# Causal ALiBi self-attention followed by a routed eight-expert feed-forward layer

A Trainium2 kernel in raw Bass, and a series of changes to it. Each change is traced through the code, then its result is given.

SP loads constants and 512-token chunks of `x`; DVE and Pool normalise them, PE projects them, and queries and keys go to DRAM as three bf16 parts each. Attention runs over 16 groups of four heads: PE computes exponent scores for group `n` and plain scores for the row maxima of group `n + 1`, ScalarE takes exponentials into three `probs` slots, and `values` accumulates in bank 6 with one 32-partition quadrant per head. Tokens are then projected, normalised and sent to expert lists in DRAM. The last phase walks 39 tiles of 128 tokens in three slots: Pool gathers rows, PE, ScalarE and DVE run one expert's feed-forward, and Pool scatters the result. Each engine runs its own program, and counted semaphores order every buffer between them.

## The inputs

The reference program's inputs, by name, type and shape:

~~~text
L0_attn_x: float32 [4, 1024, 256]
L0_attn_q_w: float32 [256, 256]
L0_attn_k_w: float32 [256, 256]
L0_attn_v_w: float32 [256, 256]
L0_attn_o_w: float32 [256, 256]
L0_ffn_centroids: float32 [8, 256]
L0_ffn_ln_g: float32 [8, 256]
L0_ffn_ln_b: float32 [8, 256]
L0_ffn_w1: float32 [8, 256, 1024]
L0_ffn_b1: float32 [8, 1024]
L0_ffn_w2: float32 [8, 1024, 256]
L0_ffn_b2: float32 [8, 256]
~~~

## The kernel

This version passes the check below. Parts that the changes do not touch are left out, as marked.

~~~python
from contextlib import ExitStack
import concourse.bass as bass
from concourse import mybir
P = 128
B, L, D = 4, 1024, 256
H, HD = 16, 16
G = 4
HG = H // G
NG = B * G
KT = L // P
HALF = L // 2
F, E = 1024, 8
DC, FC = D // P, F // P
TOK = B * L
T = TOK // P
CH = TOK // HALF
TC = HALF // P
TILES = T + E - 1
LIST = TOK
LISTS = E * LIST + E * P
NO_TOKEN = 1 << 20
PK = 2 * D + 1
EPS = 1e-5
TABS = E * (FC + 3 * DC)
LOW = -3.0e38
UNROLL = 3
KS, KE = 99, 102
QPART = (0, 0, 0, 1, 1, 2)
KPART = (0, 1, 2, 0, 1, 0)
ALU = mybir.AluOpType
ACT = mybir.ActivationFunctionType
F32, BF16, I32 = mybir.dt.float32, mybir.dt.bfloat16, mybir.dt.int32
AX = mybir.AxisListType.X
STEPS = [(0, k) for k in range(4)] + [(1, k) for k in range(8)]
NS = len(STEPS)
CHUNKS = [(3, 0), (1, 0), (2, 0), (0, 0),
          (6, 1), (5, 1), (7, 0), (7, 1), (6, 0), (5, 0), (4, 0), (4, 1)]
def first_col(s):
    half, kt = STEPS[s]
    return max(kt * P - half * HALF, 0)
def chunk_cols(s):
    t, c = CHUNKS[s]
    return min(HALF, (t + 1) * P - c * HALF)
def on_diagonal(s):
    half, kt = STEPS[s]
    return kt // 4 == half
DIAG = [s for s in range(NS) if on_diagonal(s)]
def layer_kernel(nc, x, wq, wk, wv, wo, cent, ln_g, ln_b, w1, b1, w2, b2,
                 ident, identh, before, later, mask, alibi, tokens, consts, out):
    ctx = ExitStack()
    def sb(name, shape, dt):
        return ctx.enter_context(nc.sbuf_tensor(name, shape, dt))
    def sem(name):
        return ctx.enter_context(nc.semaphore(name))
    with ctx:
        qk_dram = nc.dram_tensor("qk_parts", [2, 3, B * D, L], BF16).ap()
        pk_dram = nc.dram_tensor("packed_tokens", [TOK, PK], F32).ap()
        list_dram = nc.dram_tensor("expert_lists", [LISTS, 1], I32).ap()
        identF = sb("identF", [P, P], F32)
        identB = sb("identB", [P, P], BF16)
        beforeB = sb("beforeB", [P, P], BF16)
# ... lines 62 to 95 left out
        ARENA = 43 * 1024
        arena = sb("arena", [P, ARENA], F32)
        def carve(at, shape, dt=F32):
            n = 1
            for d in shape:
                n *= d
            cols = n if dt == F32 else n // 2
            assert at + cols <= ARENA, (at, cols)
            v = arena[:, at:at + cols]
            if dt != F32:
                v = v.bitcast(dt)
            if len(shape) == 2:
                v = v.rearrange("p (a b) -> p a b", a=shape[0])
            elif len(shape) == 3:
                v = v.rearrange("p (a b c) -> p a b c", a=shape[0], b=shape[1])
            return v, at + cols
# ... lines 112 to 142 left out
        pks, c0 = carve(a1, [2, TC, PK])
        w2s, d0 = carve(w2_at, [E, FC * D])
        gat, d0 = carve(d0, [UNROLL, PK])
        eT, d0 = carve(d0, [UNROLL, DC, P])
        hs, d0 = carve(d0, [F])
        hT, d0 = carve(d0, [FC, P])
        yo, d0 = carve(d0, [UNROLL, 2 * D])
        ps = ctx.enter_context(nc.psum_tensor("ps", [P, 8, HALF], F32))
        CONSTS = 16
        const_in = sem("const_in")
        apart = sem("apart")
        fill = sem("fill")
        ones_s = sem("ones_s")
        pool_chain = sem("pool_chain")
        tab_ready, tab_sb = sem("tab_ready"), sem("tab_sb")
        lists_clear = sem("lists_clear")
        x_got = [sem(f"x_got{f}") for f in range(2)]
        stats = sem("stats")
        var_s = sem("var_s")
        rstd_s = sem("rstd_s")
        xn_s = sem("xn_s")
        xt_ready = sem("xt_ready")
        xt_sb = sem("xt_sb")
# ... lines 166 to 230 left out
        AUG_DMAS = 2 * len(QPART) + 1
        def after(eng, s, value):
            if not (isinstance(value, int) and value <= 0):
                eng.wait_ge(s, value)
        def wait_apart(eng, s, value):
            after(eng, s, value)
            if not isinstance(value, int):
                eng.sem_inc(apart, 1)
        def chunks_of(eng, body):
            body(0, 0, False)
            body(0, 1, False)
            with eng.Fori(1, B - 1) as b:
                body(b, 0, False)
                body(b, 1, False)
            body(B - 1, 0, False)
            body(B - 1, 1, True)
        def groups_of(eng, body):
            body(0, 0)
            with eng.Fori(0, 4) as it:
                for i in range(UNROLL):
                    body(it * UNROLL + (1 + i), (1 + i) % UNROLL, rounds=it + 2 if i == 2 else it + 1)
            for n in range(NG - 3, NG):
                body(n, n % UNROLL)
        def tiles_of(eng, body):
            for u in range(UNROLL):
                body(u, u, 0)
            with eng.Fori(1, TILES // UNROLL - 1) as it:
                for u in range(UNROLL):
                    body(it * UNROLL + u, u, it)
            for u in range(UNROLL):
                body(TILES - UNROLL + u, u, TILES // UNROLL - 1)
        block = ctx.enter_context(nc.Block())
        @block.sync
        def _(sp):
            def load_x(b, f):
                src = x_rows[bass.ds(b * L + f * HALF, HALF), :].rearrange("(t p) d -> p t d", p=P)
                sp.dma_start(x_in[:, f], src).then_inc(x_got[f], 16)
            load_x(0, 0)
            sp.dma_start(identF[:, :], ident).then_inc(const_in, 16)
            for i, w in enumerate((wq, wk, wv)):
                sp.dma_start(wqkv[:, i], w.rearrange("(c p) n -> p c n", p=P)).then_inc(const_in, 16)
            load_x(0, 1)
            sp.dma_start(wos[:, :, :], wo.rearrange("(c p) n -> p c n", p=P)).then_inc(const_in, 16)
            sp.dma_start(identB[:, :], identh).then_inc(const_in, 16)
            sp.dma_start(beforeB[:, :], before).then_inc(const_in, 16)
            sp.dma_start(laterB[:, :], later).then_inc(const_in, 16)
            sp.dma_start(maskF[:, :], mask).then_inc(const_in, 16)
            sp.dma_start(tok_id[:, :], tokens).then_inc(const_in, 16)
            sp.dma_start(cst[:, :], consts).then_inc(const_in, 16)
            for at, t in ((0, b1), (E * FC, ln_g), (E * (FC + DC), ln_b), (E * (FC + 2 * DC), cent)):
                rows = t.rearrange("e (c p) -> (e c) p", p=P)
                sp.dma_start(tabs[at:at + rows.shape[0], :], rows).then_inc(const_in, 16)
            b2row = b2.rearrange("(o e) d -> o (e d)", o=1)
            sp.dma_start(b2r[:, :], b2row.broadcast_to([P, E * D])).then_inc(const_in, 16)
            sp.wait_ge(fill, 1)
            sp.dma_start(list_dram.rearrange("(p c) o -> p (c o)", p=P), no_tok[:, :]).then_inc(lists_clear, 16)
            def load_group(n, u):
                for r, (a, c) in enumerate(zip(QPART, KPART)):
                    rows = slice(16 * r, 16 * r + 16)
                    q_src = qk_dram[0, a, bass.ds(n * 64, 64), :]
                    sp.dma_start(q_aug[u][rows], q_src.rearrange("(h d) (f t) -> d f h t", h=HG, f=2)
                                 ).then_inc(aug_in[u], 16)
                    k_src = qk_dram[1, c, bass.ds(n * 64, 64), :]
                    sp.dma_start(k_aug[u][rows], k_src.rearrange("(h d) t -> d h t", h=HG)
                                 ).then_inc(aug_in[u], 16)
                sp.dma_start(k_aug[u][96:99], alibi[bass.ds(n * 3, 3)]).then_inc(aug_in[u], 16)
            def chunk(b, f, last):
                for i in range(4):
                    sp.wait_ge(part3_s, 8 * b + 4 * f + i + 1)
                    dst = qk_dram[i // 2, :, bass.ds(b * D + (i % 2) * P, P), f * HALF:(f + 1) * HALF]
                    sp.dma_start(dst.rearrange("a p t -> p a t"),
                                 parts[:, f, i].rearrange("p (a t) -> p a t", a=3)).then_inc(parts_out[f], 16)
                if not (isinstance(b, int) and b == B - 1):
                    sp.wait_ge(xn_s, 2 * b + f + 1)
                    load_x(b + 1, f)
                if isinstance(b, int) and (b, f) == (0, 1):
                    for g in range(2):
                        sp.wait_ge(parts_out[g], 64)
                    sp.wait_ge(ones_s, 1)
                    load_group(0, 0)
                    load_group(1, 1)
            chunks_of(sp, chunk)
            for f in range(2):
                sp.wait_ge(parts_out[f], 64 * B)
            def put_maxima(n, u, half):
                sp.wait_ge(mt_sb, 2 * n + half + 1)
                for a in range(3):
                    dst = q_aug[u][KS + a:KS + a + 1, half].rearrange("o h (t q) -> o (h t) q", q=P)
                    sp.dma_start(dst, mrows[16 * a:16 * a + 16, half, :]).then_inc(m_in[half], 16)
            def group(n, u, rounds=None):
                put_maxima(n, u, 1)
                if not (isinstance(n, int) and n + 2 >= NG):
                    after(sp, st_ready, n * 24)
                    load_group(n + 2, (u + 2) % UNROLL)
                if not (isinstance(n, int) and n + 1 >= NG):
                    put_maxima(n + 1, (u + 1) % UNROLL, 0)
            put_maxima(0, 0, 0)
            groups_of(sp, group)
            sp.wait_ge(pv_s, NS * NG)
            for f in range(2):
                sp.dma_start(xr[:, f], x_rows[f * HALF:(f + 1) * HALF, :].rearrange("(t p) d -> p t d", p=P)
# ... lines 332 to 344 left out
            for e in range(E):
                if e == 0:
                    sp.wait_ge(aff_ready, CH)
                sp.dma_start(w2s[:, e].rearrange("p (c d) -> p c d", c=FC),
                             w2[e].rearrange("(c p) d -> p c d", p=P)).then_inc(w2_in, 16)
            for f in range(2):
                sp.wait_ge(pk_out[f], 16 * CH // 2)
            sp.sem_inc(packed_done, 1)
            sp.wait_ge(table_s, 1)
            sp.wait_ge(lists_done, 1)
            def load_ids(k, dst, s):
                first = sp.value_load(tile_tab[0:1, 1, bass.ds(k, 1)], min_val=0, max_val=LISTS - P)
                sp.dma_start(dst[:, :], list_dram[bass.ds(first, P), :]).then_inc(s, 16)
            for u in range(UNROLL):
                load_ids(u, ids_g[u], idg_in[u])
            def tile(k, u, it):
                after(sp, out_s[u], 16 * it)
                load_ids(k, ids_s[u], ids_in[u])
                if not (isinstance(k, int) and k + UNROLL >= TILES):
                    sp.wait_ge(gat_in[u], 16 * it + 16)
                    load_ids(k + UNROLL, ids_g[u], idg_in[u])
            tiles_of(sp, tile)
            for u in range(UNROLL):
                sp.wait_ge(out_s[u], 16 * (TILES // UNROLL))
        @block.gpsimd
        def _(pool):
            links = [0]
            def link(ins):
                links[0] += 1
                ins.then_inc(pool_chain, 1)
                pool.wait_ge(pool_chain, links[0])
# ... lines 376 to 383 left out
            def inv_std(f, k, s_stats, s_var, s_rstd):
                wait_apart(pool, s_stats, 2 * k)
                pool.tensor_scalar(var[:, f], mv[:, f, :, 1], EPS, None, ALU.add).then_inc(s_var, 1)
                pool.wait_ge(s_var, k)
                pool.tensor_tensor(rstd[:, f], var[:, f], neg_half[:, :], ALU.pow).then_inc(s_rstd, 1)
            inv_std(0, 1, stats, var_s, rstd_s)
            def chunk(b, f, last):
                if not last:
                    inv_std(1 - f, 2 * b + f + 2, stats, var_s, rstd_s)
                for i in range(4):
                    k = 8 * b + 4 * f + i + 1
                    pool.wait_ge(part2_s, k)
                    pool.tensor_tensor(parts[:, f, i, 2 * HALF:], resid[:, i % 2], parts[:, f, i, HALF:2 * HALF],
                                       ALU.subtract).then_inc(part3_s, 1)
# ... lines 398 to 417 left out
            def group_values(n, u):
                src = va[:, bass.ds(n * KT * 64, KT * 64)].rearrange("p (k h d) -> p k h d", k=KT, h=HG)
                pool.tensor_copy(v_grp[u][:, :, :, 0:HD], src).then_inc(vg_s, 1)
            pool.wait_ge(v_sb, 2 * CH)
            group_values(0, 0)
            maxima_parts(0, 0)
            maxima_parts(0, 1)
            def group(n, u, rounds=None):
                is_last = isinstance(n, int) and n == NG - 1
                for s in range(NS):
                    if s == 1 and not is_last:
                        wait_apart(pool, pv_s, 12 * n)
                        group_values(n + 1, (u + 1) % UNROLL)
                    if s == 5 and not is_last:
                        maxima_parts(n + 1, 0)
                if not is_last:
                    maxima_parts(n + 1, 1)
            groups_of(pool, group)
            def put_ids(j):
                f = j % 2
                pool.wait_ge(slot_s, j + 1)
                for t in range(TC):
                    pool.indirect_dma_start(
                        out=list_dram, out_offset=bass.IndirectOffsetOnAxis(ap=slot[:, f, t:t + 1], axis=0),
                        in_=slot_tok[:, f, t:t + 1], in_offset=None,
                        bounds_check=LISTS - 1, oob_is_err=False).then_inc(ids_out[f], 16)
# ... lines 444 to 459 left out
            def gather(u, rounds):
                wait_apart(pool, idg_in[u], 16 * rounds)
                pool.indirect_dma_start(
                    out=gat[:, u], out_offset=None, in_=pk_dram,
                    in_offset=bass.IndirectOffsetOnAxis(ap=ids_g[u][:, 0:1], axis=0),
                    bounds_check=TOK - 1, oob_is_err=False).then_inc(gat_in[u], 16)
# ... lines 466 to 468 left out
            for u in range(UNROLL):
                gather(u, 1)
            def tile(k, u, it):
                wait_apart(pool, yo_s, k + 1)
                wait_apart(pool, ids_in[u], 16 * it + 16)
                pool.indirect_dma_start(
                    out=out_rows, out_offset=bass.IndirectOffsetOnAxis(ap=ids_s[u][:, 0:1], axis=0),
                    in_=yo[:, u, D:2 * D], in_offset=None,
                    bounds_check=TOK - 1, oob_is_err=False).then_inc(out_s[u], 16)
                if not (isinstance(k, int) and k + UNROLL >= TILES):
                    gather(u, it + 2)
            tiles_of(pool, tile)
        @block.scalar
        def _(act):
            def copy_xt(k, f):
                for c in range(DC):
                    act.wait_ge(xt_ready, 2 * k + c - 1)
                    act.copy(xnT[:, f, c], ps[:, c, :]).then_inc(xt_sb, 1)
# ... lines 487 to 489 left out
            def chunk(b, f, last):
                for i in range(4):
                    act.wait_ge(qk_ready, 8 * b + 4 * f + i + 1)
                    after(act, parts_out[f], 64 * b)
                    act.activation(parts[:, f, i, 0:HALF], ps[:, 2 + i, :], ACT.Copy,
                                   scale=HD ** -0.5 if i < 2 else 1.0).then_inc(part1_s, 1)
                if not last:
                    copy_xt(2 * b + f + 2, 1 - f)
                for w in range(2):
                    act.wait_ge(v_ready, 4 * b + 2 * f + w + 1)
                    dst = va[:, bass.ds(b * G * KT * 64, G * KT * 64)].rearrange("p (g k c) -> p k g c", g=G, k=KT)
                    k0 = 4 * f + 2 * w
                    for k in range(2):
                        last_copy = act.copy(dst[:, k0 + k],
                                             ps[:, 6 + w, k * D:(k + 1) * D].rearrange("p (g c) -> p g c", g=G))
                    last_copy.then_inc(v_sb, 1)
            chunks_of(act, chunk)
            def copy_mt(n, half):
                act.wait_ge(mt_ready, 2 * n + half + 1)
                after(act, m_in[half], 48 * n)
                act.copy(mrows[:, half, :], ps[0:48, 7, 0:P // 2].bitcast(BF16)).then_inc(mt_sb, 1)
            def copy_o(n, half):
                act.wait_ge(pv_s, 12 * n + (12 if half else 4))
                after(act, ot_ready, 2 * n + half - 1)
                act.copy(o_sb[:, half], ps[:, 6, :]).then_inc(o_sb_s, 1)
            def group(n, u, rounds=None):
                static = isinstance(n, int)
                for s in range(NS):
                    c = first_col(s)
                    for p in range(2):
                        act.wait_ge(st_ready, 24 * n + 2 * s + p + 1)
                        if p == 0:
                            after(act, pv_s, 12 * n + s - 2)
                        act.activation(probs[s % 3][:, 2 * p:2 * p + 2, c:], ps[:, 2 * p:2 * p + 2, c:],
                                       ACT.Exp).then_inc(exp_s, 1)
                        if s == 1 and p == 0:
                            copy_mt(n, 1)
                            if not (static and n == 0):
                                copy_o(n - 1, 1)
                        if s == 5 and p == 0:
                            copy_o(n, 0)
                        if s == 7 and p == 0 and not (static and n == NG - 1):
                            copy_mt(n + 1, 0)
            copy_mt(0, 0)
            groups_of(act, group)
            copy_o(NG - 1, 1)
            ao_v = ao.rearrange("p (b g t c) -> p b t g c", b=B, g=G, t=KT)
            def copy_stage(j):
                f = j % 2
                if j >= 2:
                    act.wait_ge(at_ready, j - 1)
                for t in range(TC):
                    last = act.copy(stage[:, f, t].rearrange("p (g c) -> p g c", g=G), ao_v[:, j // 2, 4 * f + t])
                last.then_inc(stage_s, 1)
            def copy_at(j):
                act.wait_ge(at_ready, j + 1)
                for c in range(DC):
                    last = act.copy(aoT[:, j % 2, c], ps[:, c, :])
                last.then_inc(at_sb, 1)
            def copy_yt(j):
                act.wait_ge(yt_ready, j + 1)
                for c in range(DC):
                    last = act.copy(yT[:, j % 2, c], ps[:, 4 + c, :])
                last.then_inc(yt_sb, 1)
            act.wait_ge(ao_s, 2 * NG)
            copy_stage(0)
            copy_at(0)
# ... lines 557 to 566 left out
            def expert_of(k):
                return act.value_load(tile_tab[0:1, 0, bass.ds(k, 1)], min_val=0, max_val=E - 1)
            def hidden(k):
                act.wait_ge(h_ready, 2 * k + 1)
                act.copy(hs[:, 0:HALF], ps[:, 1, :]).then_inc(h_act, 1)
            def tile(k, u, it):
                e = expert_of(k)
                act.wait_ge(gat_in[u], 16 * it + 16)
                act.activation(alph[:, u, 0:1], gat[:, u, 2 * D:2 * D + 1], ACT.Exp, scale=-1.0).then_inc(alph_s, 1)
                act.wait_ge(ht_ready, 2 * k + 1)
                for c in range(4):
                    last = act.activation(hT[:, c], ps[:, 3, c * P:(c + 1) * P], ACT.Relu,
                                          bias=tabT[:, bass.ds(e * FC + c, 1)])
                last.then_inc(ht_act, 1)
                if not (isinstance(k, int) and k == TILES - 1):
                    hidden(k + 1)
# ... lines 583 to 585 left out
        def _(dve):
            def norm_stats(src, f, k, s_stats):
                for t in range(TC):
                    last = dve.bn_stats(st6[:, f, t], src[:, f, t])
                last.then_inc(s_stats, 1)
                wait_apart(dve, s_stats, 2 * k - 1)
                for t in range(TC):
                    last = dve.bn_aggr(mv[:, f, t], st6[:, f, t])
                last.then_inc(s_stats, 1)
            def normalise(dst, src, f, k, s_rstd, s_out):
                dve.wait_ge(s_rstd, k)
                for t in range(TC):
                    last = dve.tensor_scalar(dst(t), src[:, f, t], mv[:, f, t, 0:1], rstd[:, f, t:t + 1],
                                             ALU.subtract, ALU.mult)
                last.then_inc(s_out, 1)
            for u in range(UNROLL):
                dve.memset(q_aug[u][96:KE], 1.0)
                last = dve.memset(k_aug[u][96:KE], 1.0)
            last.then_inc(ones_s, 1)
            def layer_norm(b, f, k):
                dve.wait_ge(x_got[f], 16 * b + 16)
                norm_stats(x_in, f, k, stats)
                normalise(lambda t: xn[:, f, t], x_in, f, k, rstd_s, xn_s)
            layer_norm(0, 0, 1)
            def chunk(b, f, last):
                if not last:
                    layer_norm(b + f, 1 - f, 2 * b + f + 2)
                for i in range(4):
                    k = 8 * b + 4 * f + i + 1
                    p1 = parts[:, f, i, 0:HALF]
                    dve.wait_ge(part1_s, k)
                    after(dve, part3_s, k - 2)
                    dve.scalar_tensor_tensor(out=resid[:, i % 2], in0=ps[:, 2 + i, :],
                                             scalar=HD ** -0.5 if i < 2 else 1.0, in1=p1,
                                             op0=ALU.mult, op1=ALU.subtract).then_inc(resid_s, 1)
                    dve.wait_ge(resid_s, k)
                    dve.tensor_copy(parts[:, f, i, HALF:2 * HALF], resid[:, i % 2]).then_inc(part2_s, 1)
# ... lines 623 to 663 left out
            def group(n, u, rounds=None):
                static = isinstance(n, int)
                for s in range(NS):
                    if not (static and n == NG - 1):
                        step_maxima(n + 1, s)
                    if s == 4 and not (static and n == 0):
                        attention_out(n - 1, 1)
                    if s == 8:
                        attention_out(n, 0)
# ... lines 673 to 675 left out
            def link(ins):
                links[0] += 1
                ins.then_inc(dve_chain, 1)
                dve.wait_ge(dve_chain, links[0])
# ... lines 680 to 759 left out
            dve.tensor_copy(tile_tab[:, 0, 0:TILES], tt[:, 3, 0:TILES])
            dve.tensor_copy(tile_tab[:, 1, 0:TILES], tt[:, 7, 0:TILES]).then_inc(table_s, 1)
            dve.wait_ge(table_s, 1)
            def expert_of(k):
                return dve.value_load(tile_tab[0:1, 0, bass.ds(k, 1)], min_val=0, max_val=E - 1)
            def scale_shift(k, u):
                e = expert_of(k)
                dve.wait_ge(et_ready, k + 1)
                for c in range(DC):
                    last = dve.tensor_scalar(eT[:, u, c], ps[:, 0, c * P:(c + 1) * P],
                                             tabT[:, bass.ds(e * DC + (E * FC + c), 1)],
                                             tabT[:, bass.ds(e * DC + (E * (FC + DC) + c), 1)], ALU.mult, ALU.add)
                last.then_inc(et_sb, 1)
            def hidden(k):
                dve.wait_ge(h_ready, 2 * k + 2)
                dve.tensor_copy(hs[:, HALF:], ps[:, 2, :]).then_inc(h_dve, 1)
            def tile(k, u, it):
                more = not (isinstance(k, int) and k == TILES - 1)
                if more:
                    scale_shift(k + 1, (u + 1) % UNROLL)
                e = expert_of(k)
                dve.wait_ge(ht_ready, 2 * k + 2)
                for c in range(4, FC):
                    last = dve.tensor_scalar(hT[:, c], ps[:, 4, (c - 4) * P:(c - 3) * P],
                                             tabT[:, bass.ds(e * FC + c, 1)], 0.0, ALU.add, ALU.max)
                last.then_inc(ht_dve, 1)
                if more:
                    hidden(k + 1)
                dve.wait_ge(alph_s, k + 1)
                dve.tensor_scalar(alph[:, u, 1:2], alph[:, u, 0:1], 1.0, None, ALU.add).then_inc(y_chain, 1)
                dve.wait_ge(y_chain, 3 * k + 1)
                dve.reciprocal(alph[:, u, 2:3], alph[:, u, 1:2]).then_inc(y_chain, 1)
                dve.wait_ge(ye_ready, k + 1)
                after(dve, out_s[u], 16 * it)
                dve.tensor_tensor(yo[:, u, 0:D], ps[:, 5 + u, 0:D], b2r[:, bass.ds(e * D, D)],
                                  ALU.add).then_inc(y_chain, 1)
                dve.wait_ge(y_chain, 3 * k + 3)
                dve.scalar_tensor_tensor(out=yo[:, u, D:2 * D], in0=yo[:, u, 0:D], scalar=alph[:, u, 2:3],
                                         in1=gat[:, u, D:2 * D], op0=ALU.mult, op1=ALU.add).then_inc(yo_s, 1)
            scale_shift(0, 0)
            hidden(0)
            tiles_of(dve, tile)
        @block.tensor
        def _(pe):
            def transpose(dst, src, rows=P):
                return pe.transpose(dst, src, identF[0:rows, 0:rows])
            pe.wait_ge(const_in, 16 * CONSTS)
            def turn(k, f):
                pe.wait_ge(xn_s, k)
                for c in range(DC):
                    for t in range(TC):
                        last = transpose(ps[:, c, t * P:(t + 1) * P], xn[:, f, t, c * P:(c + 1) * P])
                    last.then_inc(xt_ready, 1)
            turn(1, 0)
            transpose(ps[:, 6, 0:TABS], tabs[0:TABS, :], TABS).then_inc(tab_ready, 1)
            pe.wait_ge(tab_sb, 1)
            def chunk(b, f, last):
                k = 2 * b + f + 1
                pe.wait_ge(xt_sb, 2 * k)
                for i in range(4):
                    m = (i % 2) * P
                    after(pe, resid_s, 8 * b + 4 * f + i - 3)
                    for c in range(DC):
                        mm = pe.matmul(ps[:, 2 + i, :], wqkv[:, i // 2, c, m:m + P],
                                       xnT[:, f, c], start=(c == 0), stop=(c == DC - 1))
                    mm.then_inc(qk_ready, 1)
                if not last:
                    turn(k + 1, 1 - f)
                for w in range(2):
                    after(pe, v_sb, 4 * b + 2 * f + w - 1)
                    for t in range(2):
                        for c in range(DC):
                            at = (2 * w + t) * P
                            mm = pe.matmul(ps[:, 6 + w, t * D:(t + 1) * D], xnT[:, f, c, at:at + P],
                                           wqkv[:, 2, c, :], start=(c == 0), stop=(c == DC - 1))
                    mm.then_inc(v_ready, 1)
            chunks_of(pe, chunk)
            def score_chunk(n, u, s, h):
                t, c = CHUNKS[s]
                k = 48 * n + 4 * s + h
                after(pe, max_s, k - 1)
                pe.matmul(ps[:, 4 + h % 2, 0:chunk_cols(s)],
                          q_aug[u][0:KS, t // 4, h, (t % 4) * P:(t % 4 + 1) * P],
                          k_aug[u][0:KS, h, c * HALF:c * HALF + chunk_cols(s)],
                          start=True, stop=True).then_inc(s_ready, 1)
            def turn_maxima(n, half):
                k = 2 * n + half
                pe.wait_ge(mparts_s, k + 1)
                after(pe, mt_sb, k)
                wait_apart(pe, ao_s, 2 * n - 1 if half else 2 * n - 2)
                pe.transpose(ps[0:48, 7, 0:P // 2].bitcast(BF16), mparts.rearrange("p a c -> p (a c)"),
                             identB[:, :]).then_inc(mt_ready, 1)
            def exp_scores(n, u, s, p):
                half, kt = STEPS[s]
                c = first_col(s)
                after(pe, exp_s, 24 * n + 2 * s + p - 1)
                for h in (2 * p, 2 * p + 1):
                    mm = pe.matmul(ps[:, h, c:], k_aug[u][0:KE, h, kt * P:(kt + 1) * P],
                                   q_aug[u][0:KE, half, h, c:], start=True, stop=s not in DIAG)
                    if s in DIAG:
                        mm = pe.matmul(ps[:, h, c:c + P], identB[:, :], laterB[:, :], start=False, stop=True)
                mm.then_inc(st_ready, 1)
            def values(n, u, s, part):
                half, kt = STEPS[s]
                c = first_col(s)
                mid = (c + HALF) // 2
                cols = slice(mid, HALF) if part else slice(c, mid)
                if part == 0:
                    if s == 0:
                        pe.wait_ge(vg_s, n + 1)
                    if s in (0, 4):
                        after(pe, o_sb_s, 2 * n + half)
                    pe.wait_ge(exp_s, 24 * n + 2 * s + 2)
                for h in range(HG):
                    mm = pe.matmul(ps[32 * h:32 * h + 32, 6, cols], v_grp[u][:, kt, h, :], probs[s % 3][:, h, cols],
                                   start=(kt == 0 and part == 0), stop=(s in (3, NS - 1) and part == 1))
                if part == 1:
                    mm.then_inc(pv_s, 1)
            def turn_output(n, half, mts):
                pe.wait_ge(o_sb_s, 2 * n + half + 1)
                after(pe, ao_s, 2 * n + half)
                pe.wait_ge(mt_sb, mts)
                for t in range(TC):
                    mm = transpose(ps[:, 7, t * P:(t + 1) * P], o_sb[:, half, t * P:(t + 1) * P])
                mm.then_inc(ot_ready, 1)
            pe.wait_ge(resid_s, 4 * CH)
            pe.wait_ge(v_sb, 2 * CH)
            pe.wait_ge(aug_in[0], 16 * AUG_DMAS)
            for s in range(NS):
                for h in range(HG):
                    score_chunk(0, 0, s, h)
                if s == 6:
                    turn_maxima(0, 0)
            def group(n, u, rounds=None):
                static = isinstance(n, int)
                rounds = n // UNROLL + 1 if static else rounds
                nxt = (u + 1) % UNROLL
                is_last = static and n == NG - 1
                for s in range(NS):
                    if s == 0:
                        pe.wait_ge(m_in[0], 48 * n + 48)
                        if not is_last:
                            r = (n + 1) // UNROLL + 1 if static else (rounds + 1 if u == 2 else rounds)
                            pe.wait_ge(aug_in[nxt], 16 * AUG_DMAS * r)
                    if s == 4:
                        pe.wait_ge(m_in[1], 48 * n + 48)
                    behind = (n, u, s - 2) if s >= 2 else (n - 1, (u + 2) % UNROLL, NS - 2 + s)
                    has_values = s >= 2 or not (static and n == 0)
                    for i in range(HG):
                        if not is_last:
                            score_chunk(n + 1, nxt, s, i)
                        if i in (0, 3):
                            exp_scores(n, u, s, i // 2)
                        elif has_values:
                            values(*behind, i - 1)
                    if s == 0:
                        turn_maxima(n, 1)
                    if s == 3 and not (static and n == 0):
                        turn_output(n - 1, 1, 2 * n + 2)
                    if s == 6 and not is_last:
                        turn_maxima(n + 1, 0)
                    if s == 7:
                        turn_output(n, 0, 2 * n + 2 if is_last else 2 * n + 3)
            groups_of(pe, group)
            for s in (NS - 2, NS - 1):
                for part in range(2):
                    values(NG - 1, 0, s, part)
            turn_output(NG - 1, 1, 2 * NG)
            def turn_attention(j):
                pe.wait_ge(stage_s, j + 1)
                after(pe, at_sb, j)
                for c in range(DC):
                    for t in range(TC):
                        mm = transpose(ps[:, c, t * P:(t + 1) * P], stage[:, j % 2, t, c * P:(c + 1) * P])
                mm.then_inc(at_ready, 1)
            def project(j):
                pe.wait_ge(at_sb, j + 1)
                after(pe, x1_s, 2 * j)
                for t in range(TC):
                    for c in range(DC):
                        mm = pe.matmul(ps[:, 2 + t // 2, (t % 2) * D:(t % 2 + 1) * D],
                                       aoT[:, j % 2, c, t * P:(t + 1) * P], wos[:, c, :],
                                       start=(c == 0), stop=(c == DC - 1))
                mm.then_inc(proj_ready, 1)
            def turn_y(j):
                pe.wait_ge(y_s, j + 1)
                after(pe, yt_sb, j)
                for c in range(DC):
                    for t in range(TC):
                        mm = transpose(ps[:, 4 + c, t * P:(t + 1) * P], ys[:, j % 2, t, c * P:(c + 1) * P])
                mm.then_inc(yt_ready, 1)
            cent_at = E * (FC + 2 * DC)
            centT = tabT[:, cent_at:cent_at + E * DC].rearrange("p (e c) -> p c e", c=DC)
            def affinity(j):
                pe.wait_ge(yt_sb, j + 1)
                after(pe, oh_s, j)
                for t in range(TC):
                    for c in range(DC):
                        mm = pe.matmul(ps[:, 6, t * E:(t + 1) * E],
                                       yT[:, j % 2, c, t * P:(t + 1) * P], centT[:, c, :],
                                       start=(c == 0), stop=(c == DC - 1))
                mm.then_inc(aff_ready, 1)
            def rank(j):
                f = j % 2
                pe.wait_ge(oh_s, j + 1)
                after(pe, slot_s, j)
                for t in range(TC):
# ... lines 967 to 970 left out
                    mm = pe.matmul(dst, beforeB[:, :], ohB[:, f, t], start=False, stop=True)
                mm.then_inc(rank_ready, 1)
            turn_attention(0)
            for j in range(CH + 2):
# ... lines 975 to 985 left out
            def expert_of(k):
                return pe.value_load(tile_tab[0:1, 0, bass.ds(k, 1)], min_val=0, max_val=E - 1)
            def turn_tokens(k, u, rounds):
                pe.wait_ge(gat_in[u], 16 * rounds)
                for c in range(DC):
                    mm = transpose(ps[:, 0, c * P:(c + 1) * P], gat[:, u, c * P:(c + 1) * P])
                mm.then_inc(et_ready, 1)
            w1_cols = w1s.rearrange("p e f -> p (e f)")
            w2_cols = w2s.rearrange("p e f -> p (e f)")
            def up(k, u):
                e = expert_of(k)
                pe.wait_ge(et_sb, k + 1)
                for half in range(2):
                    for c in range(DC):
                        mm = pe.matmul(ps[:, 1 + half, :], eT[:, u, c],
                                       w1_cols[:, bass.ds(e * (DC * F) + (c * F + half * HALF), HALF)],
                                       start=(c == 0), stop=(c == DC - 1))
                    mm.then_inc(h_ready, 1)
            def turn_hidden(k):
                for half, s in ((0, h_act), (1, h_dve)):
                    pe.wait_ge(s, k + 1)
                    for c in range(4):
                        at = half * HALF + c * P
                        mm = transpose(ps[:, 3 + half, c * P:(c + 1) * P], hs[:, at:at + P])
                    mm.then_inc(ht_ready, 1)
            def down(k, u):
                e = expert_of(k)
                for half, s in ((0, ht_act), (1, ht_dve)):
                    pe.wait_ge(s, k + 1)
                    for c in range(4 * half, 4 * half + 4):
                        mm = pe.matmul(ps[:, 5 + u, 0:D], hT[:, c], w2_cols[:, bass.ds(e * (FC * D) + c * D, D)],
                                       start=(c == 0), stop=(c == FC - 1))
                mm.then_inc(ye_ready, 1)
            def tile(k, u, it):
                more = not (isinstance(k, int) and k == TILES - 1)
                nxt = (u + 1) % UNROLL
                if more:
                    turn_tokens(k + 1, nxt, it + 2 if u == 2 else it + 1)
                turn_hidden(k)
                if more:
                    up(k + 1, nxt)
                down(k, u)
            turn_tokens(0, 0, 1)
            pe.wait_ge(w1_in, 16 * E)
            up(0, 0)
            pe.wait_ge(w2_in, 16 * E)
            tiles_of(pe, tile)
def shape_constants():
    import numpy as np
    bf16 = mybir.dt.np(BF16)
    eye = np.eye(P, dtype=np.float32)
    before = np.triu(np.ones((P, P), np.float32), 1).astype(bf16)
    later = np.tril(np.full((P, P), LOW, np.float32), -1).astype(bf16)
    mask = np.zeros((P, HALF), np.float32)
    mask[:, HALF - P:] = np.triu(np.full((P, P), LOW, np.float32), 1)
    slope = np.array([2.0 ** (-8.0 / H * (i + 1)) for i in range(H)], np.float32)
    rest = slope[:, None] * np.arange(L, dtype=np.float32)[None, :]
    parts = []
    for _ in range(3):
        part = rest.astype(bf16)
        parts.append(part)
        rest = rest - part.astype(np.float32)
    alibi = np.stack(parts).reshape(3, G, HG, L).transpose(1, 0, 2, 3).reshape(G * 3, HG, L)
    alibi = np.ascontiguousarray(np.tile(alibi, (B, 1, 1)))
    tokens = np.ascontiguousarray(np.arange(TOK, dtype=np.int32).reshape(T, P).T)
    row = np.zeros(96, np.float32)
    row[0:E] = E - np.arange(E)
    row[E:2 * E] = LIST * np.arange(E)
    row[16:16 + T] = P * np.arange(T)
    row[48:48 + TILES] = np.arange(TILES)
    consts = np.ascontiguousarray(np.broadcast_to(row, (P, 96)))
    return {"ident": eye, "identh": eye.astype(bf16), "before": before, "later": later, "mask": mask,
            "alibi": alibi, "tokens": tokens, "consts": consts}
_INS = ["L0_attn_x", "L0_attn_q_w", "L0_attn_k_w", "L0_attn_v_w", "L0_attn_o_w", "L0_ffn_centroids",
        "L0_ffn_ln_g", "L0_ffn_ln_b", "L0_ffn_w1", "L0_ffn_b1", "L0_ffn_w2", "L0_ffn_b2"]
def kernel(**inputs):
    import numpy as _np
    import concourse.bacc as _bacc
    from concourse import mybir as _mybir
    from concourse.bass_utils import run_bass_kernel_spmd as _run
    nc = _bacc.Bacc("TRN2", target_bir_lowering=False, num_devices=1)
    arrays, args = {}, []
    data = {name: _np.ascontiguousarray(inputs[name]) for name in _INS}
    data.update(shape_constants())
    for name, a in data.items():
        arrays[f"in_{name}_dram"] = a
        args.append(nc.dram_tensor(f"in_{name}_dram", a.shape, _mybir.dt.from_np(a.dtype), kind="ExternalInput").ap())
    args.append(nc.dram_tensor("out_0_dram", (B, L, D), _mybir.dt.float32, kind="ExternalOutput").ap())
    layer_kernel(nc, *args)
    r = _run(nc, [arrays], core_ids=[0])
    return r.results[0]["out_0_dram"]
~~~

## The check

Each version is built for the chip and then run in the instruction-level simulator with its race detector on. The run must end, and the outputs must be finite and agree with the reference within bounds. A version can fail by a data race (a PSUM bank conflict among them), a semaphore race, a deadlock, NaN or inf, wrong values, a read of memory that it has not written, or a refusal by the build. The simulator fills memory that was never written with NaN and refuses most reads of bytes that still belong to an earlier tile.

## Change 1, to the kernel above

~~~diff
--- before.py
+++ after.py
@@ -46,7 +46,7 @@
     return kt // 4 == half
 DIAG = [s for s in range(NS) if on_diagonal(s)]
 def layer_kernel(nc, x, wq, wk, wv, wo, cent, ln_g, ln_b, w1, b1, w2, b2,
-                 ident, identh, before, later, mask, alibi, tokens, consts, out):
+                 ident, identh, before, later, mask, alibi, ones, tokens, consts, out):
     ctx = ExitStack()
     def sb(name, shape, dt):
         return ctx.enter_context(nc.sbuf_tensor(name, shape, dt))
@@ -148,11 +148,11 @@
         hT, d0 = carve(d0, [FC, P])
         yo, d0 = carve(d0, [UNROLL, 2 * D])
         ps = ctx.enter_context(nc.psum_tensor("ps", [P, 8, HALF], F32))
-        CONSTS = 16
+        weights_in = sem("weights_in")
+        CONSTS = 14
         const_in = sem("const_in")
         apart = sem("apart")
         fill = sem("fill")
-        ones_s = sem("ones_s")
         pool_chain = sem("pool_chain")
         tab_ready, tab_sb = sem("tab_ready"), sem("tab_sb")
         lists_clear = sem("lists_clear")
@@ -266,10 +266,13 @@
                 src = x_rows[bass.ds(b * L + f * HALF, HALF), :].rearrange("(t p) d -> p t d", p=P)
                 sp.dma_start(x_in[:, f], src).then_inc(x_got[f], 16)
             load_x(0, 0)
-            sp.dma_start(identF[:, :], ident).then_inc(const_in, 16)
+            sp.dma_start(identF[:, :], ident).then_inc(weights_in, 16)
             for i, w in enumerate((wq, wk, wv)):
-                sp.dma_start(wqkv[:, i], w.rearrange("(c p) n -> p c n", p=P)).then_inc(const_in, 16)
+                sp.dma_start(wqkv[:, i], w.rearrange("(c p) n -> p c n", p=P)).then_inc(weights_in, 16)
             load_x(0, 1)
+            for at, t in ((0, b1), (E * FC, ln_g), (E * (FC + DC), ln_b), (E * (FC + 2 * DC), cent)):
+                rows = t.rearrange("e (c p) -> (e c) p", p=P)
+                sp.dma_start(tabs[at:at + rows.shape[0], :], rows).then_inc(weights_in, 16)
             sp.dma_start(wos[:, :, :], wo.rearrange("(c p) n -> p c n", p=P)).then_inc(const_in, 16)
             sp.dma_start(identB[:, :], identh).then_inc(const_in, 16)
             sp.dma_start(beforeB[:, :], before).then_inc(const_in, 16)
@@ -277,11 +280,11 @@
             sp.dma_start(maskF[:, :], mask).then_inc(const_in, 16)
             sp.dma_start(tok_id[:, :], tokens).then_inc(const_in, 16)
             sp.dma_start(cst[:, :], consts).then_inc(const_in, 16)
-            for at, t in ((0, b1), (E * FC, ln_g), (E * (FC + DC), ln_b), (E * (FC + 2 * DC), cent)):
-                rows = t.rearrange("e (c p) -> (e c) p", p=P)
-                sp.dma_start(tabs[at:at + rows.shape[0], :], rows).then_inc(const_in, 16)
             b2row = b2.rearrange("(o e) d -> o (e d)", o=1)
             sp.dma_start(b2r[:, :], b2row.broadcast_to([P, E * D])).then_inc(const_in, 16)
+            for u in range(UNROLL):
+                sp.dma_start(q_aug[u][96:KS], ones.rearrange("r (f h t) -> r f h t", f=2, h=HG)).then_inc(const_in, 16)
+                sp.dma_start(k_aug[u][KS:KE], ones.rearrange("r (h t) -> r h t", h=HG)).then_inc(const_in, 16)
             sp.wait_ge(fill, 1)
             sp.dma_start(list_dram.rearrange("(p c) o -> p (c o)", p=P), no_tok[:, :]).then_inc(lists_clear, 16)
             def load_group(n, u):
@@ -295,18 +298,17 @@
                                  ).then_inc(aug_in[u], 16)
                 sp.dma_start(k_aug[u][96:99], alibi[bass.ds(n * 3, 3)]).then_inc(aug_in[u], 16)
             def chunk(b, f, last):
+                if not (isinstance(b, int) and b == B - 1):
+                    sp.wait_ge(xn_s, 2 * b + f + 1)
+                    load_x(b + 1, f)
                 for i in range(4):
                     sp.wait_ge(part3_s, 8 * b + 4 * f + i + 1)
                     dst = qk_dram[i // 2, :, bass.ds(b * D + (i % 2) * P, P), f * HALF:(f + 1) * HALF]
                     sp.dma_start(dst.rearrange("a p t -> p a t"),
                                  parts[:, f, i].rearrange("p (a t) -> p a t", a=3)).then_inc(parts_out[f], 16)
-                if not (isinstance(b, int) and b == B - 1):
-                    sp.wait_ge(xn_s, 2 * b + f + 1)
-                    load_x(b + 1, f)
                 if isinstance(b, int) and (b, f) == (0, 1):
                     for g in range(2):
                         sp.wait_ge(parts_out[g], 64)
-                    sp.wait_ge(ones_s, 1)
                     load_group(0, 0)
                     load_group(1, 1)
             chunks_of(sp, chunk)
@@ -598,10 +600,6 @@
                     last = dve.tensor_scalar(dst(t), src[:, f, t], mv[:, f, t, 0:1], rstd[:, f, t:t + 1],
                                              ALU.subtract, ALU.mult)
                 last.then_inc(s_out, 1)
-            for u in range(UNROLL):
-                dve.memset(q_aug[u][96:KE], 1.0)
-                last = dve.memset(k_aug[u][96:KE], 1.0)
-            last.then_inc(ones_s, 1)
             def layer_norm(b, f, k):
                 dve.wait_ge(x_got[f], 16 * b + 16)
                 norm_stats(x_in, f, k, stats)
@@ -803,7 +801,7 @@
         def _(pe):
             def transpose(dst, src, rows=P):
                 return pe.transpose(dst, src, identF[0:rows, 0:rows])
-            pe.wait_ge(const_in, 16 * CONSTS)
+            pe.wait_ge(weights_in, 16 * 8)
             def turn(k, f):
                 pe.wait_ge(xn_s, k)
                 for c in range(DC):
@@ -882,6 +880,7 @@
                 for t in range(TC):
                     mm = transpose(ps[:, 7, t * P:(t + 1) * P], o_sb[:, half, t * P:(t + 1) * P])
                 mm.then_inc(ot_ready, 1)
+            pe.wait_ge(const_in, 16 * CONSTS)
             pe.wait_ge(resid_s, 4 * CH)
             pe.wait_ge(v_sb, 2 * CH)
             pe.wait_ge(aug_in[0], 16 * AUG_DMAS)
@@ -1055,7 +1054,7 @@
     row[48:48 + TILES] = np.arange(TILES)
     consts = np.ascontiguousarray(np.broadcast_to(row, (P, 96)))
     return {"ident": eye, "identh": eye.astype(bf16), "before": before, "later": later, "mask": mask,
-            "alibi": alibi, "tokens": tokens, "consts": consts}
+            "alibi": alibi, "ones": np.ones((3, HG * L), bf16), "tokens": tokens, "consts": consts}
 _INS = ["L0_attn_x", "L0_attn_q_w", "L0_attn_k_w", "L0_attn_v_w", "L0_attn_o_w", "L0_ffn_centroids",
         "L0_ffn_ln_g", "L0_ffn_ln_b", "L0_ffn_w1", "L0_ffn_b1", "L0_ffn_w2", "L0_ffn_b2"]
 def kernel(**inputs):
~~~

The ones rows of `q_aug` and `k_aug` now come by DMA from a new input, the constant loads are split between `weights_in` and `const_in`, and `load_x` moves ahead in SP's `chunk`. Two things are to be checked: whether every reader of a loaded constant is ordered behind the full count of its own semaphore, and whether the ones rows land before any matmul reads them.

SP puts eight DMAs on `weights_in`: `identF`, three slices of `wqkv`, four pieces of `tabs`. `pe.wait_ge(weights_in, 16 * 8)` asks for all 128, and of the loaded constants PE's `turn` and projections read only these. `const_in` gets `wos`, `identB`, `beforeB`, `laterB`, `maskF`, `tok_id`, `cst`, `b2r` and two loads for each of three `u`: 14, which is `CONSTS`. PE's wait for 224 stands before its first matmul on `identB`, `laterB`, `beforeB` or `wos`. DVE reads `b2r` behind `ye_ready`, which PE raises later still. The readers of `maskF`, `tok_id` and `cst` stand in lines left out, none of which the change edits.

The ones fill rows 96 to 98 of `q_aug[u]` and 99 to 101 of `k_aug[u]`. `load_group` writes rows 0 to 95 and `k_aug[u][96:99]`; `put_maxima` writes `q_aug` rows 99 to 101. None of these writes overlaps the ones, and `score_chunk` and `exp_scores` follow the wait for 224.

The moved `load_x(b + 1, f)` keeps its wait for `xn_s` at `2 * b + f + 1`. DVE raises that count before its own chunk `(b, f)`, without the parts that SP awaits afterwards.

Verdict: it passes the check.

Result: the version passed the check.

## Change 2, to the kernel above

~~~diff
--- before.py
+++ after.py
@@ -33,8 +33,8 @@
 AX = mybir.AxisListType.X
 STEPS = [(0, k) for k in range(4)] + [(1, k) for k in range(8)]
 NS = len(STEPS)
-CHUNKS = [(3, 0), (1, 0), (2, 0), (0, 0),
-          (6, 1), (5, 1), (7, 0), (7, 1), (6, 0), (5, 0), (4, 0), (4, 1)]
+CHUNKS = [(3, 0), (2, 0), (1, 0), (0, 0),
+          (7, 0), (7, 1), (6, 0), (5, 0), (4, 0), (6, 1), (5, 1), (4, 1)]
 def first_col(s):
     half, kt = STEPS[s]
     return max(kt * P - half * HALF, 0)
@@ -524,12 +524,12 @@
                                        ACT.Exp).then_inc(exp_s, 1)
                         if s == 1 and p == 0:
                             copy_mt(n, 1)
-                            if not (static and n == 0):
-                                copy_o(n - 1, 1)
-                        if s == 5 and p == 0:
-                            copy_o(n, 0)
                         if s == 7 and p == 0 and not (static and n == NG - 1):
                             copy_mt(n + 1, 0)
+                    if s == 1 and not (static and n == 0):
+                        copy_o(n - 1, 1)
+                    if s == 5:
+                        copy_o(n, 0)
             copy_mt(0, 0)
             groups_of(act, group)
             copy_o(NG - 1, 1)
@@ -859,22 +859,18 @@
                     if s in DIAG:
                         mm = pe.matmul(ps[:, h, c:c + P], identB[:, :], laterB[:, :], start=False, stop=True)
                 mm.then_inc(st_ready, 1)
-            def values(n, u, s, part):
+            def values(n, u, s):
                 half, kt = STEPS[s]
                 c = first_col(s)
-                mid = (c + HALF) // 2
-                cols = slice(mid, HALF) if part else slice(c, mid)
-                if part == 0:
-                    if s == 0:
-                        pe.wait_ge(vg_s, n + 1)
-                    if s in (0, 4):
-                        after(pe, o_sb_s, 2 * n + half)
-                    pe.wait_ge(exp_s, 24 * n + 2 * s + 2)
+                if s == 0:
+                    pe.wait_ge(vg_s, n + 1)
+                if s in (0, 4):
+                    after(pe, o_sb_s, 2 * n + half)
+                pe.wait_ge(exp_s, 24 * n + 2 * s + 2)
                 for h in range(HG):
-                    mm = pe.matmul(ps[32 * h:32 * h + 32, 6, cols], v_grp[u][:, kt, h, :], probs[s % 3][:, h, cols],
-                                   start=(kt == 0 and part == 0), stop=(s in (3, NS - 1) and part == 1))
-                if part == 1:
-                    mm.then_inc(pv_s, 1)
+                    mm = pe.matmul(ps[32 * h:32 * h + 32, 6, c:], v_grp[u][:, kt, h, :], probs[s % 3][:, h, c:],
+                                   start=(kt == 0), stop=(s in (3, NS - 1)))
+                mm.then_inc(pv_s, 1)
             def turn_output(n, half, mts):
                 pe.wait_ge(o_sb_s, 2 * n + half + 1)
                 after(pe, ao_s, 2 * n + half)
@@ -903,15 +899,15 @@
                             pe.wait_ge(aug_in[nxt], 16 * AUG_DMAS * r)
                     if s == 4:
                         pe.wait_ge(m_in[1], 48 * n + 48)
-                    behind = (n, u, s - 2) if s >= 2 else (n - 1, (u + 2) % UNROLL, NS - 2 + s)
-                    has_values = s >= 2 or not (static and n == 0)
-                    for i in range(HG):
+                    for p in range(2):
+                        exp_scores(n, u, s, p)
                         if not is_last:
-                            score_chunk(n + 1, nxt, s, i)
-                        if i in (0, 3):
-                            exp_scores(n, u, s, i // 2)
-                        elif has_values:
-                            values(*behind, i - 1)
+                            score_chunk(n + 1, nxt, s, 2 * p)
+                            score_chunk(n + 1, nxt, s, 2 * p + 1)
+                    if s >= 2:
+                        values(n, u, s - 2)
+                    elif not (static and n == 0):
+                        values(n - 1, (u + 2) % UNROLL, NS - 2 + s)
                     if s == 0:
                         turn_maxima(n, 1)
                     if s == 3 and not (static and n == 0):
@@ -921,9 +917,8 @@
                     if s == 7:
                         turn_output(n, 0, 2 * n + 2 if is_last else 2 * n + 3)
             groups_of(pe, group)
-            for s in (NS - 2, NS - 1):
-                for part in range(2):
-                    values(NG - 1, 0, s, part)
+            values(NG - 1, 0, NS - 2)
+            values(NG - 1, 0, NS - 1)
             turn_output(NG - 1, 1, 2 * NG)
             def turn_attention(j):
                 pe.wait_ge(stage_s, j + 1)
@@ -1031,8 +1026,9 @@
             pe.wait_ge(w2_in, 16 * E)
             tiles_of(pe, tile)
 def shape_constants():
+    import ml_dtypes
     import numpy as np
-    bf16 = mybir.dt.np(BF16)
+    bf16 = ml_dtypes.bfloat16
     eye = np.eye(P, dtype=np.float32)
     before = np.triu(np.ones((P, P), np.float32), 1).astype(bf16)
     later = np.tril(np.full((P, P), LOW, np.float32), -1).astype(bf16)
~~~

The change reorders `CHUNKS`, merges the two parts of `values`, regroups PE's work within a step, and moves `copy_o` behind both exponentials. Two things are to be checked: whether the waits on `exp_s`, `pv_s`, `max_s` and `o_sb_s` form no cycle in the new order, and whether the row maxima of each half are complete under the new `CHUNKS` before `maxima_parts` reads them.

In step `s`, `exp_scores(n, u, s, p)` waits for `exp_s` at `24 * n + 2 * s + p - 1`, the exponential of step `s - 1` on the same banks. `values` for step `s - 2` follows and needs that step's exponentials. ScalarE's `pv_s` wait at `12 * n + s - 2` names `values` of step `s - 3`, issued in PE's step `s - 1`. `copy_o(n - 1, 1)` asks for 12n, raised at the end of PE's step 1; `copy_o(n, 0)` asks for 12n + 4, raised at the end of step 5. PE wants their `o_sb_s` counts in `values` at the ends of steps 2 and 6. `max_s` at `k - 1` names the score chunk two earlier, in the same bank. Every wait points to earlier work, so no cycle forms.

`CHUNKS` holds the same twelve pairs. Its first four are row tiles 0 to 3 with chunk 0, all that the causal first half needs. Its last eight give tiles 4 to 7 both chunks, and the old list already held both orders of a tile's two chunks. The halves are complete after 16 and 48 score chunks, and the split that `maxima_parts` serves stays at entry 4.

Verdict: it passes the check.

Result: the version passed the check.

## Change 3, on top of change 2

~~~diff
--- before.py
+++ after.py
@@ -252,9 +252,7 @@
             for n in range(NG - 3, NG):
                 body(n, n % UNROLL)
         def tiles_of(eng, body):
-            for u in range(UNROLL):
-                body(u, u, 0)
-            with eng.Fori(1, TILES // UNROLL - 1) as it:
+            with eng.Fori(0, TILES // UNROLL - 1) as it:
                 for u in range(UNROLL):
                     body(it * UNROLL + u, u, it)
             for u in range(UNROLL):
~~~

The change drops the unrolled first round of `tiles_of` and starts its `Fori` at 0. Two things are to be checked: whether the waits whose value is `16 * it`, issued by `after` on a loop variable, are valid and harmless in the round where it is 0, and whether the loop and the tail together visit each of the `TILES` tiles once with matching semaphore counts.

A loop variable is no `int`, so `after(sp, out_s[u], 16 * it)` and `after(dve, out_s[u], 16 * it)` now emit a wait in round 0 too, with the value 0. A count of 0 on `out_s[u]` satisfies it on arrival. In that round slot `u` has had no scatter in this phase, so neither `ids_s[u]` nor `yo[:, u]` has an earlier reader to be held for.

`TILES` is 32 + 8 - 1 = 39 and `UNROLL` is 3. `Fori(0, 12)` runs `it` from 0 to 11 and visits tiles 0 to 35; the tail visits 36 to 38 with `it` = 12. Each slot gets 13 scatters, 208 counts, which is the closing `16 * (TILES // UNROLL)`.

Index loads and gathers are three ahead: each loop tile adds the one for `k + UNROLL`, up to 38, and the tail's static `k` adds none. In round 0 `turn_tokens` asks for rounds 1, 1 and 2 of slots 1, 2 and 0, which are the gathers issued for tiles 1, 2 and 3.

Verdict: it passes the check.

Result: the version passed the check.

## Change 4, on top of change 1

~~~diff
--- before.py
+++ after.py
@@ -801,7 +801,7 @@
         def _(pe):
             def transpose(dst, src, rows=P):
                 return pe.transpose(dst, src, identF[0:rows, 0:rows])
-            pe.wait_ge(weights_in, 16 * 8)
+            pe.wait_ge(const_in, 16 * CONSTS)
             def turn(k, f):
                 pe.wait_ge(xn_s, k)
                 for c in range(DC):
~~~

PE's first wait now names `const_in` at `16 * CONSTS` in place of `weights_in` at `16 * 8`. Two things are to be checked: whether `const_in` can reach its full count before PE has done any work, and whether PE's reads of `identF`, `wqkv` and `tabs` are ordered behind the DMAs that fill them.

All fourteen `const_in` DMAs stand in SP's program before `sp.wait_ge(fill, 1)`, behind `load_x(0, 0)`, `load_x(0, 1)` and the weight loads, which carry no waits. 14 × 16 = 224 is therefore reached without any work of PE, and PE's later wait for the same count is met as well.

`identF`, the slices of `wqkv` and the pieces of `tabs` raise `weights_in`, which this wait does not name. SP issues all eight ahead of the first `const_in` DMA, that of `wos`. `wos` has 128 as its slowest dimension on both sides, so it runs on all 16 SDMA engines.

The Trainium skill's page "DMA: Bandwidth & Descriptors" states that an engine consumes SP's descriptors in ring order, and that a semaphore increment is a strongly ordered write, landing only after every earlier write from that engine. The full 224 includes the increment of `wos` from each of the 16 engines. Every engine's share of the eight earlier loads has then landed, so PE's transposes and matmuls read filled memory.

Verdict: it passes the check.

Result: the version passed the check.

## Change 5, on top of change 2

~~~diff
--- before.py
+++ after.py
@@ -350,6 +350,8 @@
             for f in range(2):
                 sp.wait_ge(pk_out[f], 16 * CH // 2)
             sp.sem_inc(packed_done, 1)
+            for u in range(UNROLL):
+                sp.sem_inc(out_s[u], 16)
             sp.wait_ge(table_s, 1)
             sp.wait_ge(lists_done, 1)
             def load_ids(k, dst, s):
~~~

SP now adds 16 to each `out_s[u]` after `packed_done`, before the tile phase begins. Two things are to be checked: whether a wait for `16 * it` on `out_s[u]` still means that the slot's previous scatter is done with `ids_s[u]` and `yo`, and whether SP's closing wait on `out_s[u]` still covers the last scatter into `out_rows`.

`load_ids(k, ids_s[u], ids_in[u])` fills a slot; Pool's scatter waits for `ids_in[u]`, reads the slot and raises `out_s[u]` by 16. In round 0 SP loads `ids_s[0]` for tile 0 with no wait. In round 1 `after(sp, out_s[u], 16 * it)` asks for 16, and SP's own increment has already put `out_s[0]` there.

In round 0 SP's `tile` waits only for the first gathers, `gat_in[u]` at 16, while tile 0's scatter still needs `yo_s` at 1, a whole tile's computation. The landing of tile 0's ids is counted in `ids_in[0]` and before tile 3's load comes back to SP only through the scatter's `out_s[0]`. That link is gone, so the load for tile 3 writes `ids_s[0]` unordered against the load for tile 0. On a chip tile 0's scatter could then use tile 3's ids.

The closing wait for 208 now holds after twelve of a slot's thirteen scatters, and DVE's wait before `yo` is one short too. Both lie behind more work than SP's load in round 1, which breaks first.

Verdict: it fails with a data race.

Result: the version failed with a data race.

~~~text
RaceCondition: Single-core race (core 0)
WRITE(ids_s0) without proper synchronization with prior op WRITE(ids_s0) that updates ids_in0 to 16, but this WRITE only waited on ids_in0 >= 0. Both are SDMA packets (numbered per (queue, engine) ring, over the whole run, in the order their producers registered them): prior is packets on HWDGE queue of SP (qSPDynamicHW) engines 0,1,2,3,4,5,6,7,8,9,10,11,12,13,14,15 (#396 on engine 0); current is packets on HWDGE queue of SP (qSPDynamicHW) engines 0,1,2,3,4,5,6,7,8,9,10,11,12,13,14,15 (#402 on engine 0): same ring (engine 0), but no packet from #396 up to (not including) #402 carries DMB or WB [cut]
[cut]
~~~

## Change 6, on top of change 2

~~~diff
--- before.py
+++ after.py
@@ -33,8 +33,8 @@
 AX = mybir.AxisListType.X
 STEPS = [(0, k) for k in range(4)] + [(1, k) for k in range(8)]
 NS = len(STEPS)
-CHUNKS = [(3, 0), (2, 0), (1, 0), (0, 0),
-          (7, 0), (7, 1), (6, 0), (5, 0), (4, 0), (6, 1), (5, 1), (4, 1)]
+CHUNKS = [(3, 0), (1, 0), (2, 0), (0, 0),
+          (6, 1), (5, 1), (7, 0), (7, 1), (6, 0), (5, 0), (4, 0), (4, 1)]
 def first_col(s):
     half, kt = STEPS[s]
     return max(kt * P - half * HALF, 0)
~~~

The change puts `CHUNKS` into another order within each half and leaves the regrouped step schedule alone. Two things are to be checked: whether the first four entries still complete the maxima that `maxima_parts(n + 1, 0)` reads, and whether `step_maxima` combines a row tile's two chunks correctly when chunk 1 is scored before chunk 0.

The first four entries are now (3, 0), (1, 0), (2, 0), (0, 0): row tiles 0 to 3, each with key chunk 0. `chunk_cols` gives them 512, 256, 384 and 128 columns, so each tile's causal range lies in that one chunk. Steps 0 to 3 issue these 16 score chunks, and PE's `turn_maxima(n + 1, 0)` waits for `mparts_s` only in step 6. Half 0 is complete with entry 4, the split that `maxima_parts(n + 1, 0)` serves.

The other eight entries give tiles 4 to 7 both chunks once, with (6, 1) and (5, 1) ahead of (6, 0) and (5, 0). `score_chunk` takes rows, columns and width from the pair in `CHUNKS[s]`; its bank `4 + h % 2` and its wait `max_s` at `k - 1` do not depend on the pair.

The list equals, entry for entry, the one printed in the kernel. No hunk of this diff, or of the diff that made the version it starts from, lies in DVE's block. `step_maxima(n + 1, s)` thus meets the pairs in the order of the printed kernel, which passes, and each tile's maximum covers both chunks.

Verdict: it passes the check.

Result: the version passed the check.

## Change 7, on top of change 2

~~~diff
--- before.py
+++ after.py
@@ -358,7 +358,7 @@
             for u in range(UNROLL):
                 load_ids(u, ids_g[u], idg_in[u])
             def tile(k, u, it):
-                after(sp, out_s[u], 16 * it)
+                sp.wait_ge(out_s[u], 16 * it + 16)
                 load_ids(k, ids_s[u], ids_in[u])
                 if not (isinstance(k, int) and k + UNROLL >= TILES):
                     sp.wait_ge(gat_in[u], 16 * it + 16)
~~~

In SP's `tile`, the wait on `out_s[u]` before `load_ids` into `ids_s[u]` now asks for `16 * it + 16`, where it asked for `16 * it`. Two things are to be checked: whether `ids_s[u]` is rewritten only after the slot's earlier scatter has read it, and whether the awaited count on `out_s[u]` can be reached without the load that stands behind the wait.

`ids_s[u]` is read by Pool's scatter, which raises `out_s[u]` by 16. The load of round `it` may overwrite the slot once `it` scatters are done, a count of `16 * it`. The new wait asks for one scatter more, so no id is overwritten too early and the first place holds.

The second place closes a circle in round 0. SP stops at tile 0 until `out_s[0]` is 16, and it is 0. Those 16 counts come from Pool's scatter of tile 0. Pool has issued its three gathers, and `yo_s` reaches 1 from the gathered rows. Pool then waits for `ids_in[0]` at 16. That count comes from `load_ids(k, ids_s[u], ids_in[u])` for tile 0, the line behind SP's wait. The loads that SP made before `tiles_of` raised `idg_in[u]`, another semaphore.

`ids_in[0]` stays at 0 because SP waits for Pool, and `out_s[0]` stays at 0 because Pool waits for SP. Neither engine can move again, and the run cannot end.

Verdict: it deadlocks.

Result: the version deadlocked.

~~~text
DeadlockException: Deadlock detected!
simulate(): machine quiescent with 25 timeline(s) still parked — deadlock:
  Core 0: SP waits for PL, PL waits for SP.
  The program has branches, so an instruction said to be still to come may never run.
  Core 0: SP is stuck at I-607 (TensorL
~~~
